# A change to a kernel

A Trainium2 kernel in raw Bass. Each change is traced through the code before it is run; then its result is given, and at the end why.

## The inputs

From the reference program:

~~~python
kernel_name = 'mk_macaron_d2_jaxref_r8_6435d7'
~~~

The reference program's inputs, by name, type and shape:

~~~text
L0_attn_x: float32 [8, 256, 128]
L0_attn_Wq: float32 [4, 128, 128]
L0_attn_bq: float32 [4, 128]
L0_attn_Wk: float32 [4, 128, 128]
L0_attn_bk: float32 [4, 128]
L0_attn_Wv: float32 [4, 128, 128]
L0_attn_bv: float32 [4, 128]
L0_attn_Wo: float32 [4, 128, 128]
L0_attn_bo: float32 [4, 128]
L0_attn_ln1_s: float32 [4, 128]
L0_attn_ln1_b: float32 [4, 128]
L0_attn_W1: float32 [4, 128, 512]
L0_attn_b1: float32 [4, 512]
L0_attn_W2: float32 [4, 512, 128]
L0_attn_b2: float32 [4, 128]
L0_attn_ln2_s: float32 [4, 128]
L0_attn_ln2_b: float32 [4, 128]
L0_ffn_router_w: float32 [8, 128]
L0_ffn_experts_bias: float32 [8]
L0_ffn_w1: float32 [8, 128, 256]
L0_ffn_w3: float32 [8, 128, 256]
L0_ffn_w2: float32 [8, 256, 128]
L0_ffn_sw1: float32 [1, 128, 256]
L0_ffn_sw3: float32 [1, 128, 256]
L0_ffn_sw2: float32 [1, 256, 128]
L1_attn_W_attn: float32 [128, 384]
L1_attn_b_attn: float32 [384]
L1_attn_W_proj: float32 [128, 128]
L1_attn_b_proj: float32 [128]
L1_ffn_gate_w: float32 [8, 128]
L1_ffn_w1: float32 [8, 128, 512]
L1_ffn_w2: float32 [8, 512, 128]
~~~

## The kernel

This version passes the check below. Parts that the changes do not touch are left out, as marked.

~~~python
from contextlib import ExitStack
import concourse.bass as bass
from concourse import mybir
F32 = mybir.dt.float32
F32R = mybir.dt.float32r
BF16 = mybir.dt.bfloat16
U32 = mybir.dt.uint32
I32 = mybir.dt.int32
ALU = mybir.AluOpType
ACT = mybir.ActivationFunctionType
AX = mybir.AxisListType
P = 128
SEQS, SEQ = 8, 256
TOK = SEQS * SEQ
TB = 512
NTB = TOK // TB
TILES = TOK // P
TPB = TB // P
SPB = TB // SEQ
EXP = 8
# ... lines 21 to 28 left out
HEADS, HD = 16, 8
# ... lines 30 to 33 left out
HALF1 = SEQS // 2
UNITS1 = EXP * FT // 2
LAG1, RING1 = 2, 4
ALL0 = NTB * UNITS0
# ... lines 38 to 41 left out
COL = {n: k for k, n in enumerate(PAR_NAMES)}
# ... lines 43 to 51 left out
LN_FFN0, LN_FFN0B, LN_FFN1, LN_ATTN1, LN_FFN1B = range(5)
HALVED = (LN_FFN0, LN_FFN0B, LN_ATTN1)
# ... lines 54 to 63 left out
def a0_count(names, entry):
    def count(name, b):
        return entry + b * len(names) + names.index(name) + 1
# ... lines 67 to 75 left out
class Steps:
    def __init__(self, eng, sem):
        self.eng, self.sem, self.base, self.n = eng, sem, 0, 0
    def did(self, ins):
        self.n += 1
        ins.then_inc(self.sem, 1)
        return self.base + self.n
    def wait(self, mark=None):
        self.eng.wait_ge(self.sem, self.base + self.n if mark is None else mark)
# ... lines 85 to 96 left out
def macaron(nc, a, const, out):
    es = ExitStack()
    with es:
# ... lines 100 to 132 left out
        ln_v = sb("ln_v", [P, NTB, TPB])
        ln_r = sb("ln_r", [P, NTB, TPB])
        ln_t = sb("ln_t", [P, NTB, TPB])
# ... lines 136 to 151 left out
        lg = h1("lg", [P, TILES, EXP])
        mx = h1("mx", [P, TILES, 8])
        ix = h1("ix", [P, TILES, 8], U32)
        ixf = h1("ixf", [P, TILES, 2])
        pr = h1("pr", [P, 2, TILES])
        e21 = h1("e21", [P, TILES])
        oh1 = h1("oh1", [P, TILES, EXP])
        oh2 = h1("oh2", [P, TILES, EXP])
        cwc = h1("cwc", [P, EXP, TILES])
# ... lines 161 to 163 left out
        x_tok = fd("x_tok", [P, TILES, P])
# ... lines 165 to 186 left out
        xt_hi = fe("xt_hi", [P, TILES, P], F32R)
        xt_lo = fe("xt_lo", [P, TILES, P], F32R)
        ysc = Region(fe.at)("ysc", [P, 4, TPB, P])
# ... lines 190 to 197 left out
        oht = Region(oht_at)("oht", [P, 4, TPB, SEQ])
        scm = fe("scm", [P, TILES])
        sce = fe("sce", [P, TILES, EXP])
        scs = fe("scs", [P, TILES])
        scr = fe("scr", [P, TILES])
# ... lines 203 to 208 left out
        gcol = fe("gcol", [P, SEQS, EXP // 2])
        icol = fe("icol", [P, SEQS, EXP // 2])
# ... lines 211 to 217 left out
        bstm = aa("bstm", [P, 2, HG])
        stk = [aa("stk0", [P, 2, HG, TB], F32R), Region(oht_at)("stk1", [P, 2, HG, TB], F32R)]
        hm = aa("hm", [P, 2, TB], F32R)
        vT = aa("vT", [P, TB])
        vaug = [aa("vaug0", [P, TPB, HEADS, 32]), Region(hid_at)("vaug1", [P, TPB, HEADS, 32])]
        ex = aa("ex", [P, SPB, 3, 4, TB])
        smax = aa("smax", [P, 2, 2, 4, HG])
        mneg_r = aa("mneg_r", [P, 2, 2, 4, HG], F32R)
        mneg = aa("mneg", [P, 2, 2, 2, HEADS])
        mT = aa("mT", [2 * HEADS, TB], F32R)
        ot = aa("ot", [P, HG, SEQ])
        orec = aa("orec", [P, 2, HEADS])
        yo = aa("yo", [P, 2, TPB, P])
        yoT_hi = aa("yoT_hi", [P, TB], F32R)
        yoT_lo = aa("yoT_lo", [P, TB], F32R)
        cmask = aa("cmask", [P, TB], BF16)
        ft_ = Region(max(fe.at, aa.at))
        wa_raw = ft_("wa_raw", [P, 4 * P])
        rope = ft_("rope", [P, HG * P + 3])
        ps = es.enter_context(nc.psum_tensor("ps", [P, 8, TB], F32))
        OUT0 = (4, 5, 6, 7)
        LG_BANK, CW_BANK = OUT0[0], OUT0[3]
        cw_dram = nc.dram_tensor("cw_spread", [EXP, TOK], F32, kind="Internal").ap()
        def unit0(n):
            if n < SHARED0:
                return n // HT0, 0, n % HT0
            tb, k = divmod(n - SHARED0, EXP * HT0)
            return tb, 1 + k // HT0, k % HT0
        def last0(tb):
# ... lines 247 to 255 stand in the diff
            half, k = divmod(g, UNITS1)
            return half, k // 2, k % 2
        XT_BANKS = (0, 1, 6, 7)
        OUT_BANK = (3, 3, 3, 7)
        TURN_BANK = (2, 2, 2, 6)
        A0_WO, A0_XC2, A0_VAR, A0_K, A0_Q, A0_V, A0_XC1 = range(7)
        A0_UP = (A0_XC1, 7, A0_K, A0_Q)
        def blk(t, tb):
            return t[:, tb * TB:(tb + 1) * TB] if isinstance(tb, int) else t[:, bass.ds(tb * TB, TB)]
        def at_(i):
            return slice(i, i + 1) if isinstance(i, int) else bass.ds(i, 1)
        x_loaded = [sem(f"x_loaded{t}") for t in range(NTB)]
        par_loaded = sem("par_loaded")
        w0_loaded = [sem(f"w0_loaded{e}") for e in range(3)]
        wb_loaded = sem("wb_loaded")
        a0_in = sem("a0_in")
        a0_matmul = [sem(f"a0_matmul{t}") for t in range(NTB)]
        a0_square = [sem(f"a0_square{t}") for t in range(NTB)]
        a0_scalar = [sem(f"a0_scalar{t}") for t in range(NTB)]
        a0_vector = [sem(f"a0_vector{t}") for t in range(NTB)]
        ident_ready, const_ready = sem("ident_ready"), sem("const_ready")
        pool_step, act_step, dve_step = sem("pool_step"), sem("act_step"), sem("dve_step")
        xT_ready = sem("xT_ready")
        par_ready, centre_ready = sem("par_ready"), sem("centre_ready")
        ln_in = sem("ln_in")
        xc_ready, sq_ready = sem("xc_ready"), sem("sq_ready")
        var_ready, rs_ready = sem("var_ready"), sem("rs_ready")
        y_done = sem("y_done")
        log_done = sem("log_done")
        lxc_ready, lsq_ready, lxc_copied = sem("lxc_ready"), sem("lsq_ready"), sem("lxc_copied")
        lvar_ready, root_ready, spread_ready = sem("lvar_ready"), sem("root_ready"), sem("spread_ready")
# ... lines 287 to 302 left out
        sc_ready, sub_done, sce_done, prb_ready = sem("sc_ready"), sem("sub_done"), sem("sce_done"), sem("prb_ready")
        pT_ready, top_ready, gi_ps = sem("pT_ready"), sem("top_ready"), sem("gi_ps")
# ... lines 305 to 323 left out
        def _(sp):
            xf = a["L0_attn_x"].rearrange("s t d -> (s t) d")
            for t in range(NTB):
                sp.dma_start(x_tok[:, t * TPB:(t + 1) * TPB, :],
# ... lines 328 to 332 left out
            for k, name in enumerate(PAR_NAMES):
# ... lines 334 to 387 left out
            sp.wait_ge(z_ready, NTB * LN_FFN0B + NTB)
# ... lines 389 to 399 left out
            for s in range(SEQS):
                w = slice(s % SPB * SEQ, (s % SPB + 1) * SEQ)
# ... lines 402 to 409 left out
            for t in range(NTB):
                sp.wait_ge(out_copied, t + 1)
                sp.dma_start(of[t * TB:(t + 1) * TB, :].rearrange("(q p) d -> p q d", p=P),
                             z[:, t * TB:(t + 1) * TB].rearrange("p (q d) -> p q d", q=TPB)).then_inc(out_stored, 16)
# ... lines 414 to 416 left out
        def _(pe):
            def norm_parts(u0, src, busy=()):
                o = NTB * TABLED.index(u0 // NTB)
                def xc(tb):
                    pe.wait_ge(ln_in, u0 + tb + 1)
                    for t, what, value in busy:
                        if t == tb:
                            pe.wait_ge(what, value)
                    pe.matmul(ps[:, BANK_XC + tb, :], centre[:], src(tb), start=True, stop=True).then_inc(xc_ready, 1)
                def var(tb):
                    pe.wait_ge(sq_ready, o + tb + 1)
                    if tb >= 2:
                        pe.wait_ge(log_done, o + tb - 1)
                    pe.matmul(ps[:, BANK_VAR + tb % 2, :], mean_w[:], ln_sq[:, tb, :],
                              start=True, stop=True).then_inc(var_ready, 1)
                def rest(made=0):
                    if made == 0:
                        xc(0)
                        made = 1
                    for tb in range(made, NTB):
                        xc(tb)
                        var(tb - made)
                    for tb in range(NTB - made, NTB):
                        var(tb)
                return xc, rest
            def layer_norm(u0, src, busy=()):
                norm_parts(u0, src, busy)[1]()
            def ln_centre(n, tb):
                pe.wait_ge(ln_in, NTB * n + tb + 1)
                pe.matmul(ps[:, LN_BANK[n][tb], :], centre[:], blk(xr, tb), start=True, stop=True).then_inc(lxc_ready, 1)
# ... lines 447 to 453 stand in the diff
                pe.wait_ge(root_ready, later(n, tb))
                pe.wait_ge(lxc_copied, later(n, tb))
                for q in range(TPB):
                    ins = pe.matmul(ps[:, LN_BANK[n][tb], q * P:(q + 1) * P], ln_r[:, tb, q:q + 1].broadcast_to([P, P]), ident[:],
                                    start=True, stop=True)
                ins.then_inc(spread_ready, 1)
            def scores(n, tb):
                pe.wait_ge(lxc_copied, later(n, tb))
                for t in range(tb * TPB, (tb + 1) * TPB):
                    ins = pe.matmul(ps[:, SC1, t * EXP:(t + 1) * EXP], z[:, t * P:(t + 1) * P],
                                    par[:, COL_GW:COL_GW + EXP], start=True, stop=True)
                if tb == NTB - 1:
                    ins.then_inc(sc_ready, 1)
            def ffn0(call, ln):
                u0, U = NTB * ln, call * ALL0
                def logits(tb):
                    pe.wait_ge(z_ready, u0 + tb + 1)
                    for t in range(tb * TPB, (tb + 1) * TPB):
                        ins = pe.matmul(ps[:, LG_BANK, t * EXP:(t + 1) * EXP], z[:, t * P:(t + 1) * P],
                                        par[:, COL_RW:COL_RW + EXP], start=True, stop=True)
                    if tb == NTB - 1:
                        ins.then_inc(lg_ready, 1)
                def weights():
                    pe.wait_ge(cw_ready, call + 1)
                    pe.transpose(ps[:, CW_BANK, 0:P], cwc[:].rearrange("p e t -> p (e t)"), ident[:]).then_inc(cwT_ps, 1)
                def up(n):
                    tb, e, j = unit0(n)
                    if n >= 2:
                        pe.wait_ge(prod_done, U + n - 1)
                    if call == 0 and j == 0 and (e > 0 or n == 0) and tb == 0:
                        if e <= 4:
                            pe.wait_ge(w0_split, e + 1)
                        else:
                            pe.wait_ge(w0_low, e - 4)
                    for b, c in ((0, 0), (2, H0)):
                        w = slice(c + j * P, c + (j + 1) * P)
                        ins = mm3(pe, ps[:, b + n % 2, :], w0_hi[:, e, w], w0_lo[:, e, w], blk(z_hi, tb), blk(z_lo, tb))
                    ins.then_inc(gu_ready, 1)
                def down(n):
                    tb, e, j = unit0(n)
                    pe.wait_ge(flo_done, U + n + 1)
                    if n == SHARED0 - HT0:
                        pe.wait_ge(cwT_ready, call + 1)
                    w = slice(2 * H0 + j * P, 2 * H0 + (j + 1) * P)
                    mm3(pe, ps[:, OUT0[tb], :], w0_hi[:, e, w], w0_lo[:, e, w], fh[:, n % RING0, :], fl[:, n % RING0, :],
                        start=(e == 0 and j == 0), stop=(e == EXP and j == HT0 - 1)).then_inc(w2_done, 1)
                if call == 1:
                    for tb in range(NTB - 1):
                        ln_spread(ln, tb)
                    ln_variance(ln, NTB - 1)
                    pe.wait_ge(z_ready, u0 + 1)
                    up(0)
                    ln_spread(ln, NTB - 1)
                    logits(0)
                else:
                    logits(0)
                    up(0)
                for tb in range(1, NTB):
                    logits(tb)
                for n in range(1, ALL0):
# ... lines 514 to 536 stand in the diff
                pe.wait_ge(wb_loaded, 16 * (5 + NBLK))
                pe.wait_ge(a0_in, NTB)
                def centred(t, bank, n, b):
                    if b < 0:
                        pe.wait_ge(a0_in, t + 1)
                        src = blk(xr, t)
                    else:
                        pe.wait_ge(a0_vector[t], V0(f"res{n}", b))
                        src = blk(res, t)
                    pe.matmul(ps[:, bank, :], centre[:], src, start=True, stop=True).then_inc(a0_matmul[t], 1)
                def variance(t, bank, n, b):
                    pe.wait_ge(a0_scalar[t], S0(f"sq{n}", b))
                    pe.matmul(ps[:, bank, :], mean_w[:], ln_sq[:, t, :], start=True, stop=True).then_inc(a0_matmul[t], 1)
                def qkv(t, b, n):
                    w = wb[:, b, (1, 0, 2)[n] * P:(1, 0, 2)[n] * P + P]
                    pe.matmul(ps[:, (A0_K, A0_Q, A0_V)[n], :], w, blk(z, t), start=True, stop=True).then_inc(a0_matmul[t], 1)
                def project(t, b):
                    pe.wait_ge(a0_vector[t], V0("V1", b))
                    pe.matmul(ps[:, A0_WO, :], wb[:, b, 3 * P:4 * P], dn[:, t % 2, :], start=True, stop=True).then_inc(a0_matmul[t], 1)
                def up(t, bank, b, k):
                    pe.wait_ge(a0_vector[t], V0("z1", b))
                    pe.matmul(ps[:, bank, :], wb[:, b, (4 + k) * P:(5 + k) * P], blk(z, t),
                              start=True, stop=True).then_inc(a0_matmul[t], 1)
                def down(t, b, k):
                    pe.wait_ge(a0_scalar[t], S0(f"g{k}", b))
                    w = slice(4 * P + F1 + k * P, 4 * P + F1 + (k + 1) * P)
                    pe.matmul(ps[:, A0_WO, :], wb[:, b, w], hid[:, k, :],
                              start=(k == 0), stop=(k == FT - 1)).then_inc(a0_matmul[t], 1)
                for period in range(PERIODS):
                    (ta, ba), rb, rc, rd = a0_roles(period)
# ... lines 567 to 609 left out
                for tb in range(NTB - 1):
                    ln_centre(LN_FFN0B, tb)
                for tb in range(NTB - 1):
                    ln_variance(LN_FFN0B, tb)
                for t in range(NTB):
                    pe.wait_ge(a0_vector[t], V0("z2", NBLK - 1))
                ln_centre(LN_FFN0B, NTB - 1)
# ... lines 617 to 621 left out
            def attn1_weights():
                pe.wait_ge(wqkT_done, 1)
                for n, bank in enumerate((X1[1], Y1[0])):
# ... lines 625 to 629 left out
            def ffn1(call, ln):
                u0 = NTB * ln
                n0, G0, E0 = call * SEQS, call * 2 * UNITS1, call * 2 * EXP
                for tb in range(NTB):
                    pe.wait_ge(lxc_copied, later(ln, tb))
                    for q in range(TPB):
                        ins = pe.transpose(ps[:, XT1[tb], q * P:(q + 1) * P], z[:, tb * TB + q * P:tb * TB + (q + 1) * P], ident[:])
                    ins.then_inc(xt_ps, 1)
                pe.wait_ge(prb_ready, call + 1)
                for half in range(2):
                    ins = pe.transpose(ps[0:SEQS * EXP, PT1, half * P:(half + 1) * P],
# ... lines 641 to 643 left out
                for n, t in enumerate((gates, gidx_f)):
                    ins = pe.transpose(ps[:, GI1, n * 64:(n + 1) * 64], t[:].rearrange("r d k -> r (d k)"), ident[0:64, 0:64])
                ins.then_inc(gi_ps, 1)
# ... lines 647 to 665 left out
                def up(g):
                    half, e, p = unit1(g)
                    if e == 0 and p == 0:
                        pe.wait_ge(xg_done, n0 + (half + 1) * HALF1)
# ... lines 670 to 673 left out
                    x = slice(e * TB + half * SEQ, e * TB + (half + 1) * SEQ)
                    for f in range(2):
                        w = slice((2 * p + f) * P, (2 * p + f + 1) * P)
# ... lines 677 to 691 left out
                def outputs(n):
                    pe.wait_ge(ye_done, E0 + (n // HALF1 + 1) * EXP)
# ... lines 694 to 697 left out
                    for q in range(TPB):
                        ins = pe.transpose(ps[:, X1[n % 2], q * P:(q + 1) * P], yt[:, n, q * P:(q + 1) * P], ident[:])
                    ins.then_inc(yT_ps, 1)
                def scatter(n):
# ... lines 702 to 706 left out
                    for q in range(TPB):
                        ins = pe.matmul(ps[:, Y1[tb % 2], s * SEQ:(s + 1) * SEQ], ysc[:, n % 4, q, :], oht[:, n % 4, q, :],
                                        start=(q == 0), stop=(q == TPB - 1))
# ... lines 710 to 718 left out
                for g in range(2 * UNITS1):
# ... lines 720 to 723 left out
                    if half == 0:
                        if k in (1, 2):
                            indices(HALF1 + k - 1)
                        if k in (4, 7, 10, 13):
                            gather(HALF1 + (k - 4) // 3)
                        if k in (4, 7):
                            indices(HALF1 + 2 + (k - 4) // 3)
# ... lines 731 to 741 left out
                scatter(HALF1 - 1)
                for n in range(HALF1, SEQS):
                    outputs(n)
                    if n > HALF1:
                        scatter(n - 1)
                scatter(SEQS - 1)
            def attn1():
                u0 = NTB * LN_ATTN1
                z0 = NTB * HALVED.index(LN_ATTN1)
# ... lines 751 to 754 left out
                def project_in(tb, quad):
                    bank = 4 * quad
                    for k in range(4 * quad, 4 * quad + 4):
                        hg, n = divmod(k, 2)
                        w = slice(hg * P, (hg + 1) * P)
                        mm3(pe, ps[:, bank + k % 4, :], wst_hi[:, n, w], wst_lo[:, n, w], blk(z_hi, tb), blk(z_lo, tb)).then_inc(qk_ready, 1)
                def products(out, s, a_, b_, lo_a, lo_b, width, hgs, stop):
                    for k, hg in enumerate(hgs):
# ... lines 763 to 790 left out
                def outputs(s, hgs):
                    for hg in hgs:
                        for g in range(4):
                            h = 4 * hg + g
                            lo = hg % 2 * SEQ
                            rows = slice(32 * g, 32 * g + 32)
# ... lines 797 to 812 left out
                def values_turned(tb):
                    pe.wait_ge(vT_done, tb + 1)
                    for q in range(TPB):
                        ins = pe.transpose(ps[:, 1, q * P:(q + 1) * P], vT[:, q * P:(q + 1) * P], ident[:])
                    ins.then_inc(vt_ready, 1)
                def turn(tb):
                    pe.wait_ge(yo_done, SPB * (tb + 1))
                    for q in range(TPB):
# ... lines 821 to 830 left out
                for s in range(-1, SEQS + 1):
# ... lines 832 to 851 left out
                    if s >= 1:
                        if s == SEQS:
                            ln_variance(LN_FFN1B, 0)
                            ln_variance(LN_FFN1B, 1)
# ... lines 856 to 903 left out
                    if s == SEQS - 1:
                        ln_centre(LN_FFN1B, 0)
                        ln_centre(LN_FFN1B, 1)
                turn(NTB - 1)
                ln_centre(LN_FFN1B, 2)
                project_out(NTB - 1)
                scores(LN_FFN1B, 0)
                ln_variance(LN_FFN1B, 2)
                ln_centre(LN_FFN1B, NTB - 1)
                scores(LN_FFN1B, 1)
                scores(LN_FFN1B, 2)
                ln_variance(LN_FFN1B, NTB - 1)
                scores(LN_FFN1B, NTB - 1)
            pe.wait_ge(ident_ready, 1)
            for t in range(NTB):
                pe.wait_ge(x_loaded[t], 16)
                for q in range(TPB):
                    ins = pe.transpose(ps[:, XT_BANKS[t], q * P:(q + 1) * P], x_tok[:, t * TPB + q, :], ident[:])
# ... lines 922 to 931 left out
            ffn0(1, LN_FFN0B)
            ffn1(0, LN_FFN1)
            attn1()
            ffn1(1, LN_FFN1B)
            for t in range(NTB):
                pe.wait_ge(ln_in, NTB * (LN_FFN1B + 1) + t + 1)
                for q in range(TPB):
# ... lines 939 to 941 left out
        def _(act):
            own = Steps(act, act_step)
            def norm_parts(u0, which, halves=True):
                o = NTB * TABLED.index(u0 // NTB)
# ... lines 946 to 953 left out
                def high(tb):
                    act.wait_ge(y_done, NTB * HALVED.index(u0 // NTB) + tb + 1)
# ... lines 956 to 979 left out
            def ln_square(n, tb):
                act.wait_ge(lxc_ready, later(n, tb))
                act.activation(ln_sq[:, tb, :], ps[:, LN_BANK[n][tb], :], ACT.Square).then_inc(lsq_ready, 1)
            def ln_copy(n, tb):
                act.wait_ge(lxc_ready, later(n, tb))
                act.copy(blk(z, tb), ps[:, LN_BANK[n][tb], :]).then_inc(lxc_copied, 1)
            def ln_high(n, tb):
                act.wait_ge(y_done, NTB * HALVED.index(n) + tb + 1)
                act.copy(blk(z_hi, tb), blk(z, tb)).then_inc(zh_done, 1)
            def ffn0(call, ln):
                U, W = call * ALL0, call * (ALL0 - SHARED0)
                act.preload_act_table_set("silu_and_others")
                if call == 1:
                    ln_square(ln, NTB - 1)
                    ln_copy(ln, NTB - 1)
                    for tb in range(NTB - 1):
                        ln_high(ln, tb)
                def gate(n):
                    act.wait_ge(gu_ready, U + n + 1)
                    if n >= 2:
                        act.wait_ge(prod_done, U + n - 1)
                    act.activation(fs[:, n % 2, :], ps[:, n % 2, :], ACT.Silu).then_inc(silu_done, 1)
                def high(n):
                    if n < SHARED0:
                        act.wait_ge(prod_done, U + n + 1)
                    else:
                        act.wait_ge(weighed, W + n - SHARED0 + 1)
                    if n >= RING0:
                        act.wait_ge(w2_done, U + n - RING0 + 1)
                    act.copy(fh[:, n % RING0, :], fp[:, n % RING0, :]).then_inc(fhi_done, 1)
                def weigh_two():
                    act.wait_ge(e21_in, call + 1)
                    act.activation(e21[:], e21[:], ACT.Tanh, scale=0.5).then_inc(e21_ready, 1)
                def weights():
                    act.wait_ge(cwT_ps, call + 1)
                    act.copy(cwT[:], ps[:, CW_BANK, 0:P]).then_inc(cwT_ready, 1)
                def split_high(e):
                    act.wait_ge(w0_loaded[2], 16 * W0_LOADS[2])
                    act.copy(w0_hi[:, e, :], w0_raw[:, e, :]).then_inc(w0_hi_ready, 1)
                for n in range(ALL0):
                    gate(n)
                    if call == 1 and n == 0:
                        ln_high(ln, NTB - 1)
                    if n == 1:
# ... lines 1024 to 1040 stand in the diff
            def attn0():
                def column(name, b):
                    return par[:, COL[name] * NBLK + b:COL[name] * NBLK + b + 1]
                def square(t, bank, n, b):
                    act.wait_ge(a0_matmul[t], M0(f"xc{n}", b))
                    act.activation(ln_sq[:, t, :], ps[:, bank, :], ACT.Square).then_inc(a0_scalar[t], 1)
                def root(t, n, b):
                    act.wait_ge(a0_matmul[t], M0(f"var{n}", b))
                    which = 0 if b < 0 else 1
                    act.activation(ln_rs[:, t, :], ps[:, A0_VAR, :], ACT.Ln, bias=eps[:, which:which + 1]).then_inc(a0_scalar[t], 1)
                    act.wait_ge(a0_scalar[t], S0(f"ln{n}", b))
                    act.activation(ln_rs[:, t, :], ln_rs[:, t, :], ACT.Exp, scale=-0.5).then_inc(a0_scalar[t], 1)
                def features(t, b):
                    act.wait_ge(a0_matmul[t], M0("k", b))
                    act.activation(ek[:, t % 2, :], ps[:, A0_K, :], ACT.Exp, bias=column("bk", b)).then_inc(a0_scalar[t], 1)
                    act.wait_ge(a0_matmul[t], M0("q", b))
                    act.activation(eq[:, t % 2, :], ps[:, A0_Q, :], ACT.Exp, bias=column("bq", b)).then_inc(a0_scalar[t], 1)
                def inverse(t, b):
                    act.wait_ge(a0_vector[t], V0("dn1", b))
                    act.activation(zr[:, t % 2, :], dn[:, t % 2, :], ACT.Ln).then_inc(a0_scalar[t], 1)
                    act.wait_ge(a0_scalar[t], S0("ln_z", b))
                    act.activation(zr[:, t % 2, :], zr[:, t % 2, :], ACT.Exp, scale=-1.0).then_inc(a0_scalar[t], 1)
                def gelu1(t, b):
                    act.wait_ge(a0_matmul[t], M0("wo", b))
                    act.activation(a1[:, t % 2, :], ps[:, A0_WO, :], ACT.Gelu_apprx_tanh, scale=-1.0,
                                   bias=column("bo", b)).then_inc(a0_scalar[t], 1)
                def gelu2(t, b):
                    act.wait_ge(a0_scalar[t], S0("gelu1", b))
                    act.activation(a2[:, t % 2, :], a1[:, t % 2, :], ACT.Gelu_apprx_tanh).then_inc(a0_scalar[t], 1)
                def hidden(t, b, k):
# ... lines 1071 to 1110 left out
                for tb in range(NTB - 1):
                    ln_square(LN_FFN0B, tb)
                for tb in range(NTB - 1):
                    ln_copy(LN_FFN0B, tb)
            def ffn1(call, ln):
# ... lines 1116 to 1118 left out
                def turned(tb):
                    t = NTB * call + tb
                    act.wait_ge(xt_ps, t + 1)
                    act.wait_ge(root_ready, later(ln, tb))
                    if tb >= 2:
                        act.wait_ge(xt_done, t - 1)
                    for q in range(TPB):
                        ins = act.activation(xtf[:, tb % 2, q * P:(q + 1) * P], ps[:, XT1[tb], q * P:(q + 1) * P], ACT.Copy,
# ... lines 1127 to 1129 left out
                    act.copy(xt_hi[:, tb * TPB:(tb + 1) * TPB, :], xtf[:, tb % 2, :].rearrange("p (q d) -> p q d", d=P)).then_inc(xth_done, 1)
# ... lines 1131 to 1145 left out
                def attn1_high():
                    act.wait_ge(wa_loaded, 16 * 3)
                    act.wait_ge(wa_ps, 2)
                    for n, bank in enumerate((X1[1], Y1[0])):
                        own.did(act.copy(wst_hi[:, n, :], ps[:, bank, :]))
                    own.did(act.copy(wvp_hi[:].rearrange("p n c -> p (n c)"), wa_raw[:, 2 * P:]))
                    own.wait()
                    act.sem_inc(wst_done, 1)
                def gated(n):
# ... lines 1155 to 1157 left out
                    for q in range(TPB):
                        ins = act.activation(ysc[:, n % 4, q, :], ps[:, X1[n % 2], q * P:(q + 1) * P], ACT.Copy, scale=gcol[:, n, q:q + 1])
# ... lines 1160 to 1165 left out
                for n in range(HALF1):
                    gathered(n)
                for g in range(2 * UNITS1):
                    half, k = divmod(g, UNITS1)
                    gelu(g)
                    if half == 0:
                        if k < EXP // 2:
                            split_high(EXP // 2 + k)
                        if k in (4, 7, 10, 13):
                            gathered(HALF1 + (k - 4) // 3)
# ... lines 1176 to 1180 left out
                for n in range(HALF1, SEQS):
                    gated(n)
            def attn1():
# ... lines 1184 to 1211 left out
                for s in range(-1, SEQS + 1):
# ... lines 1213 to 1230 left out
                    if s == SEQS - 1:
                        ln_square(LN_FFN1B, 0)
                        ln_square(LN_FFN1B, 1)
                        ln_copy(LN_FFN1B, 0)
                        ln_copy(LN_FFN1B, 1)
                turn(NTB - 1)
                ln_square(LN_FFN1B, 2)
                ln_copy(LN_FFN1B, 2)
                ln_square(LN_FFN1B, NTB - 1)
                ln_copy(LN_FFN1B, NTB - 1)
# ... lines 1241 to 1248 left out
            ffn0(1, LN_FFN0B)
            ffn1(0, LN_FFN1)
            attn1()
            ffn1(1, LN_FFN1B)
            for t in range(NTB):
                act.wait_ge(outT_ready, t + 1)
                act.copy(z[:, t * TB:(t + 1) * TB], ps[:, t, :]).then_inc(out_copied, 1)
        @block.vector
        def _(dve):
            own = Steps(dve, dve_step)
            def halves(hi, lo, src):
                own.did(dve.tensor_copy(hi, src))
                own.wait()
                return dve.tensor_tensor(lo, src, f32(hi), ALU.subtract)
            def layer_norm(u0):
                o = NTB * TABLED.index(u0 // NTB)
                def normal(tb):
                    dve.wait_ge(rs_ready, o + tb + 1)
                    dve.tensor_tensor(blk(z, tb), ps[:, BANK_XC + tb, :], ln_rs[:, tb, :], ALU.mult).then_inc(y_done, 1)
                    dve.wait_ge(y_done, zh0 + tb + 1)
                def low(tb):
                    dve.wait_ge(zh_done, zh0 + tb + 1)
                    dve.tensor_tensor(blk(z_lo, tb), blk(z, tb), f32(blk(z_hi, tb)), ALU.subtract).then_inc(z_ready, 1)
                zh0 = NTB * HALVED.index(u0 // NTB)
                for tb in range(NTB):
                    normal(tb)
                    if tb >= 1:
                        low(tb - 1)
                low(NTB - 1)
# ... lines 1278 to 1284 stand in the diff
                own.wait()
                for step in range(ROOT_STEPS):
                    own.did(dve.tensor_tensor(t, r, r, ALU.mult))
                    own.wait()
                    own.did(dve.scalar_tensor_tensor(out=t, in0=t, scalar=-0.5, in1=v, op0=ALU.mult, op1=ALU.mult))
                    own.wait()
                    ins = dve.scalar_tensor_tensor(out=r, in0=t, scalar=1.5, in1=r, op0=ALU.add, op1=ALU.mult)
                    if step < ROOT_STEPS - 1:
                        own.did(ins)
                        own.wait()
                ins.then_inc(root_ready, last + 1 - first)
            def ln_scale(n, tb):
                dve.wait_ge(spread_ready, later(n, tb))
                dve.tensor_tensor(blk(z, tb), ps[:, LN_BANK[n][tb], :], blk(z, tb), ALU.mult).then_inc(y_done, 1)
            def ln_low(n, tb):
                dve.wait_ge(zh_done, NTB * HALVED.index(n) + tb + 1)
                dve.tensor_tensor(blk(z_lo, tb), blk(z, tb), f32(blk(z_hi, tb)), ALU.subtract).then_inc(z_ready, 1)
            def ffn0(call, ln):
                U, W = call * ALL0, call * (ALL0 - SHARED0)
                out_done = a0_in if call == 0 else ln_in
                full = [P, TILES, EXP]
                def best():
                    dve.wait_ge(lg_ready, call + 1)
                    own.did(dve.tensor_tensor(lg[:], ps[:, LG_BANK, 0:TILES * EXP].rearrange("p (t e) -> p t e", e=EXP),
                                              bias_e[:, None, :].broadcast_to(full), ALU.add))
                    own.wait()
                    for t in range(TILES):
                        own.did(dve.max(mx[:, t, :], lg[:, t, :]))
                    own.wait()
                    dve.tensor_tensor(e21[:], mx[:, :, 0], mx[:, :, 1], ALU.subtract).then_inc(e21_in, 1)
# ... lines 1315 to 1317 left out
                def choose():
                    own.wait()
# ... lines 1320 to 1323 left out
                    own.wait()
# ... lines 1325 to 1327 left out
                    own.wait()
                    for n, oh in ((0, oh1), (1, oh2)):
                        own.did(dve.tensor_tensor(oh[:], oh[:], pr[:, n, :, None].broadcast_to(full), ALU.mult))
                    own.wait()
# ... lines 1332 to 1344 left out
                def add(tb):
                    dve.wait_ge(w2_done, U + last0(tb) + 1)
                    dve.scalar_tensor_tensor(out=blk(xr, tb), in0=ps[:, OUT0[tb], :], scalar=0.5, in1=blk(xr, tb),
# ... lines 1348 to 1366 left out
                places(0, TILES // 2)
                product(2)
                places(TILES // 2, TILES)
                product(3)
                choose()
                for n in range(4, ALL0):
# ... lines 1373 to 1375 left out
                    if call == 0 and n in W0_EARLY:
                        split(1 + W0_EARLY.index(n))
                    if n - LAG0 - 2 in LAST0:
                        add(LAST0.index(n - LAG0 - 2))
                add(NTB - 1)
                if call == 1:
                    ln_root(LN_FFN1, 0, NTB - 1)
            def attn0():
# ... lines 1384 to 1410 left out
                def features(t, b):
# ... lines 1412 to 1418 left out
                    for s in range(SPB):
                        w, n = slice(s * SEQ, (s + 1) * SEQ), t * SPB + s
# ... lines 1421 to 1430 left out
                    for s in range(SPB):
                        w, n = slice(s * SEQ, (s + 1) * SEQ), t * SPB + s
                        dve.tensor_scalar(dn[:, i, w], qq[:, i, w], ksum[:, n:n + 1], EPS_Z, ALU.mult,
                                          ALU.add).then_inc(a0_vector[t], 1)
                def sums(t, b):
                    dve.wait_ge(a0_matmul[t], M0("v", b))
                    for s in range(SPB):
                        w, n = slice(s * SEQ, (s + 1) * SEQ), t * SPB + s
# ... lines 1439 to 1441 left out
                def value(t, b):
# ... lines 1443 to 1449 left out
                    for s in range(SPB):
                        w, n = slice(s * SEQ, (s + 1) * SEQ), t * SPB + s
# ... lines 1452 to 1479 left out
            def ffn1(call, ln):
                n0, G0, E0 = call * SEQS, call * 2 * UNITS1, call * 2 * EXP
                full = [P, TILES, EXP]
                dve.wait_ge(sc_ready, call + 1)
                dve.wait_ge(root_ready, later(ln, NTB - 1))
                own.did(dve.tensor_tensor(sce[:], ps[:, SC1, 0:TILES * EXP].rearrange("p (t e) -> p t e", e=EXP),
                                          ln_r[:].rearrange("p b q -> p (b q)")[:, :, None].broadcast_to(full), ALU.mult))
                own.wait()
                own.did(dve.tensor_reduce(scm[:], sce[:], AX.X, ALU.max))
                own.wait()
                dve.tensor_tensor(sce[:], sce[:], scm[:, :, None].broadcast_to(full), ALU.subtract).then_inc(sub_done, 1)
                dve.wait_ge(sce_done, call + 1)
                own.did(dve.tensor_reduce(scs[:], sce[:], AX.X, ALU.add))
                own.wait()
                own.did(dve.reciprocal(scr[:], scs[:]))
                own.wait()
                for half in range(2):
                    ins = dve.tensor_tensor(prb[:, half, :, :], sce[:].rearrange("p (n h) e -> p h n e", h=2)[:, half],
                                            scr[:].rearrange("p (n h) -> p h n", h=2)[:, half, :, None].broadcast_to([P, SEQS, EXP]),
                                            ALU.mult)
                    if half == 0:
                        own.did(ins)
                own.wait()
                ins.then_inc(prb_ready, 1)
                dve.wait_ge(pT_ready, call + 1)
                own.did(dve.tensor_copy(tk[:, 0, :], ps[0:SEQS * EXP, PT1, 0:SEQ]))
                for r in range(CAP // 8):
                    w = slice(8 * r, 8 * r + 8)
                    own.wait()
                    own.did(dve.max(gates[:, 0, w], tk[:, r % 2, :]))
                    own.wait()
                    own.did(dve.max_index(gidx[:, w], gates[:, 0, w], tk[:, r % 2, :]))
                    if r < CAP // 8 - 1:
                        own.did(dve.match_replace(tk[:, (r + 1) % 2, :], gates[:, 0, w], tk[:, r % 2, :], -1.0))
                own.wait()
                own.did(dve.tensor_copy(gates[:, 1, :], gates[:, 0, :]))
                own.did(dve.tensor_copy(gidx_f[:], gidx[:, None, :].broadcast_to([SEQS * EXP, 2, CAP])))
                own.wait()
# ... lines 1518 to 1529 stand in the diff
                        dve.wait_ge(xg_ps, n0 + n - 1)
                    for half in range(2):
                        ins = dve.tensor_scalar(onehot[:, n % 2, half, :], ps[:, X1[n % 2], :], iota_p[:, half:half + 1], None, ALU.is_equal)
                        if half == 0:
                            own.did(ins)
                    ins.then_inc(oh_done, 1)
                def output(n):
                    half, e = divmod(n, EXP)
                    dve.wait_ge(hw2_done, G0 + 2 * n + 2)
                    dve.tensor_scalar(yt[:, half * HALF1:(half + 1) * HALF1, e * CAP:(e + 1) * CAP],
                                      ps[:, OUT1[n % 2], 0:SEQ].rearrange("p (n k) -> p n k", k=CAP), 0.5, None,
                                      ALU.mult).then_inc(ye_done, 1)
                def attn1_turned():
                    dve.wait_ge(wa_ps, 1)
                    dve.tensor_copy(wqkT[:].rearrange("p n c -> p (n c)"), ps[:, X1[0], 0:2 * P]).then_inc(wqkT_done, 1)
                def attn1_halves():
                    dve.wait_ge(wst_done, 1)
                    for n, bank in enumerate((X1[1], Y1[0])):
                        own.did(dve.tensor_tensor(wst_lo[:, n, :], ps[:, bank, :], f32(wst_hi[:, n, :]), ALU.subtract))
                    own.did(dve.tensor_tensor(wvp_lo[:].rearrange("p n c -> p (n c)"), wa_raw[:, 2 * P:],
                                              f32(wvp_hi[:]).rearrange("p n c -> p (n c)"), ALU.subtract))
                    own.did(dve.tensor_copy(bst[:].rearrange("p n h -> p (n h)"), ps[:, Y1[1], 0:2 * HG]))
                    own.wait()
                    for n in range(2):
                        own.did(dve.tensor_scalar(bstm[:, n, :], bst[:, n, :], rope[:, HG * P + n:HG * P + n + 1], None, ALU.mult))
                    own.did(dve.tensor_scalar(bst[:, 1, :], bst[:, 1, :], rope[:, HG * P + 2:HG * P + 3], None, ALU.add))
                    own.wait()
                    dve.sem_inc(wa_done, 1)
                def places(n):
                    if n >= 4:
                        dve.wait_ge(scat_ready, n0 + n - 3)
                    for q in range(TPB):
                        ins = dve.tensor_scalar(oht[:, n % 4, q, :], iota_t[:], icol[:, n, q:q + 1], None, ALU.is_equal)
                        if q < TPB - 1:
                            own.did(ins)
                    ins.then_inc(oht_done, 1)
# ... lines 1566 to 1573 stand in the diff
                select(6)
                output(1)
                output(2)
                select(7)
                for n in range(3, EXP):
                    output(n)
                if call == 0:
                    attn1_turned()
                places(0)
                if call == 0:
                    attn1_halves()
                output(EXP)
                places(1)
                output(EXP + 1)
                places(2)
                places(3)
                output(EXP + 2)
                output(EXP + 3)
                places(4)
                output(EXP + 4)
                places(5)
                add(0)
                output(EXP + 5)
                output(EXP + 6)
                places(6)
                output(EXP + 7)
                places(7)
                for tb in range(1, NTB):
                    add(tb)
            def attn1():
                layer_norm(NTB * LN_ATTN1)
                def normalise(s):
# ... lines 1606 to 1608 left out
                    own.wait()
# ... lines 1610 to 1625 left out
                def maximum(s, k, n):
                    dve.wait_ge(s_ready, 3 * s + n + 1)
                    bank = 4 if k == 1 else 0
                    hgs = slice(0, HG) if k == 0 else slice(2 * k - 2, 2 * k)
# ... lines 1630 to 1632 left out
                def maxima(s):
# ... lines 1634 to 1637 left out
                    own.wait()
                    own.did(dve.tensor_copy(mneg[:, s % 2, :, 0, :], hi))
                    own.wait()
# ... lines 1641 to 1668 left out
                ln_root(LN_FFN1B, 0, NTB - 1)
# ... lines 1670 to 1676 left out
            own.wait()
# ... lines 1678 to 1680 left out
            own.wait()
# ... lines 1682 to 1684 left out
            ffn0(1, LN_FFN0B)
            ffn1(0, LN_FFN1)
            attn1()
            ffn1(1, LN_FFN1B)
        @block.gpsimd
        def _(pool):
            own = Steps(pool, pool_step)
            own.did(pool.memset(ident[:], 0.0))
            own.wait()
# ... lines 1694 to 1697 left out
            for n, v in enumerate((EPS_OUT, EPS_IN, EPS_Z)):
                own.did(pool.memset(eps[:, n:n + 1], v))
            own.wait()
# ... lines 1701 to 1703 left out
            own.wait()
# ... lines 1705 to 1708 left out
            own.wait()
# ... lines 1710 to 1714 left out
            own.wait()
            pool.sem_inc(const_ready, 1)
            def ffn0(call):
                U = call * ALL0
                for n in range(ALL0):
# ... lines 1720 to 1723 left out
                    if call == 0 and n in W0_LATE:
                        e = 5 + W0_LATE.index(n)
                        pool.wait_ge(w0_hi_ready, W0_LATE.index(n) + 1)
                        pool.tensor_tensor(w0_lo[:, e, :], w0_raw[:, e, :], f32(w0_hi[:, e, :]), ALU.subtract).then_inc(w0_low, 1)
            def ffn1(call):
                def turned(tb):
                    pool.wait_ge(xtf_done, NTB * call + tb + 1)
                    pool.wait_ge(xth_done, NTB * call + tb + 1)
                    w = slice(tb * TPB, (tb + 1) * TPB)
# ... lines 1733 to 1747 left out
                for n in range(HALF1):
# ... lines 1749 to 1751 left out
                for n in range(HALF1, SEQS):
                    gathered(n)
            def attn1_masks():
                pool.wait_ge(ln_in, NTB * LN_ATTN1 + NTB)
                own.did(pool.memset(cmask[:], 0.0))
                own.wait()
                own.did(pool.affine_select(out=cmask[:], in_=cmask[:], pattern=[[0, TB // P], [-1, P]],
                                           compare_op=ALU.is_ge, fill=NEG, base=0, channel_multiplier=1))
                own.wait()
                pool.sem_inc(cmask_done, 1)
                for v in vaug:
                    own.did(pool.memset(v[:], 0.0))
                    own.wait()
                    own.did(pool.memset(v[:, :, :, HD:HD + 1], 1.0))
                own.wait()
# ... lines 1767 to 1786 left out
def _const():
# ... lines 1788 to 1792 left out
    for h in range(HEADS):
        hg, g = divmod(h, 4)
        for part in range(PARTS):
            for m in range(HD // 2):
                even, odd = h * HD + 2 * m, h * HD + 2 * m + 1
                to = hg * P + 32 * g + HD * part + 2 * m
                c[even, to], c[odd, to] = cos[h, m], -sin[h, m]
                c[odd, to + 1], c[even, to + 1] = cos[h, m], sin[h, m]
# ... lines 1801 to 1811 left out
def kernel(**inputs):
# ... lines 1813 to 1822 left out
    for i, (shape, dtype) in enumerate(_OUTS):
# ... lines 1824 to 1828 left out
~~~

## The check

Each version is built for the chip and then run in the instruction-level simulator with its race detector on. The run must end, and the outputs must be finite and agree with the reference within bounds. A version can fail by a data race, a semaphore race, a deadlock, NaN or inf, wrong values, a read of memory that it has not written, or a refusal by the build. The simulator fills memory that was never written with NaN and refuses most reads of bytes that still belong to an earlier tile.

## Change 1, to the kernel above

~~~diff
--- before.py
+++ after.py
@@ -247,9 +247,10 @@
             return SHARED0 + (tb + 1) * EXP * HT0 - 1
         LAST0 = [last0(tb) for tb in range(NTB)]
         H1, OUT1, X1, Y1 = (0, 1), (2, 3), (4, 5), (6, 7)
-        XT1, SC1, PT1, GI1 = (5, 6, 7, 0), 4, 1, 2
+        XT1, SC1, PT1, GI1 = (6, 7, 0, 1), 4, 3, 2
         LN_BANK = {LN_FFN0B: (4, 5, 6, 7), LN_FFN1: OUT0, LN_FFN1B: (0, 1, 3, 5)}
-        LN_VAR = {LN_FFN0B: 3, LN_FFN1: 2, LN_FFN1B: 2}
+        LN_VAR = {LN_FFN0B: 3, LN_FFN1: OUT0[1], LN_FFN1B: 2}
+        VAR_AT = TILES * EXP
         def later(n, tb):
             return NTB * sorted(LN_BANK).index(n) + tb + 1
         def unit1(g):
@@ -447,7 +448,7 @@
             def ln_variance(n, tb):
                 pe.wait_ge(lsq_ready, later(n, tb))
                 for q in range(TPB):
-                    c = tb * TPB + q
+                    c = VAR_AT + tb * TPB + q
                     ins = pe.matmul(ps[:, LN_VAR[n], c:c + 1], ln_sq[:, tb, q * P:(q + 1) * P], mean_w[:, 0:1], start=True, stop=True)
                 ins.then_inc(lvar_ready, 1)
             def ln_spread(n, tb):
@@ -514,23 +515,23 @@
                     up(n)
                     if n >= LAG0:
                         down(n - LAG0)
+                    if call == 1:
+                        if n - 8 in LAST0[:NTB - 1]:
+                            ln_centre(LN_FFN1, LAST0.index(n - 8))
+                        if n - 11 in LAST0[:NTB - 1]:
+                            scores(LN_FFN1, LAST0.index(n - 11))
+                        if n - 11 == LAST0[1]:
+                            pe.wait_ge(lxc_copied, later(LN_FFN1, 1))
+                            ln_variance(LN_FFN1, 0)
+                            ln_variance(LN_FFN1, 1)
+                        if n - 11 == LAST0[2]:
+                            ln_variance(LN_FFN1, 2)
                     if n == LAG0 + 1:
                         weights()
                 for n in range(ALL0 - LAG0, ALL0):
                     down(n)
-                    if call == 1 and n == ALL0 - 4:
-                        ln_centre(LN_FFN1, 0)
-                        ln_centre(LN_FFN1, 1)
-                    if call == 1 and n == ALL0 - 3:
-                        ln_centre(LN_FFN1, 2)
-                    if call == 1 and n == ALL0 - 2:
-                        ln_variance(LN_FFN1, 0)
-                        ln_variance(LN_FFN1, 1)
                 if call == 1:
-                    ln_variance(LN_FFN1, 2)
                     ln_centre(LN_FFN1, NTB - 1)
-                    for tb in range(NTB - 1):
-                        scores(LN_FFN1, tb)
                     ln_variance(LN_FFN1, NTB - 1)
                     scores(LN_FFN1, NTB - 1)
             def attn0():
@@ -1024,17 +1025,15 @@
                         weigh_two()
                     if n >= 1:
                         high(n - 1)
+                    if call == 1 and n - 9 in LAST0[:NTB - 1]:
+                        ln_square(LN_FFN1, LAST0.index(n - 9))
+                        ln_copy(LN_FFN1, LAST0.index(n - 9))
                     if n == LAG0 + 1:
                         weights()
                     if call == 0 and n in W0_LATE:
                         split_high(5 + W0_LATE.index(n))
                 high(ALL0 - 1)
                 if call == 1:
-                    ln_square(LN_FFN1, 0)
-                    ln_square(LN_FFN1, 1)
-                    ln_square(LN_FFN1, 2)
-                    for tb in range(NTB - 1):
-                        ln_copy(LN_FFN1, tb)
                     ln_square(LN_FFN1, NTB - 1)
                     ln_copy(LN_FFN1, NTB - 1)
                     act.preload_act_table_set(LN_EXP)
@@ -1278,7 +1277,7 @@
             def ln_root(n, first, last):
                 v, r, t = (x[:, first:last + 1, :] for x in (ln_v, ln_r, ln_t))
                 dve.wait_ge(lvar_ready, later(n, last))
-                own.did(dve.tensor_scalar(v, ps[:, LN_VAR[n], first * TPB:(last + 1) * TPB].rearrange("p (b q) -> p b q", q=TPB),
+                own.did(dve.tensor_scalar(v, ps[:, LN_VAR[n], VAR_AT + first * TPB:VAR_AT + (last + 1) * TPB].rearrange("p (b q) -> p b q", q=TPB),
                                           EPS_OUT, None, ALU.add))
                 own.wait()
                 own.did(dve.tensor_scalar(r.bitcast(I32), v.bitcast(I32), -0.5, ROOT_SEED, ALU.mult, ALU.add))
@@ -1518,12 +1517,13 @@
                 sh = [SEQS * EXP, EXP, CAP]
                 dve.tensor_tensor(blockd[:], gidx_f[:, 0:1, :].broadcast_to(sh), m8[:, :, None].broadcast_to(sh),
                                   ALU.mult).then_inc(top_ready, 1)
-                dve.wait_ge(gi_ps, call + 1)
-                for odd in range(2):
-                    r = slice(64 * odd, 64 * odd + 64)
-                    for k, t in enumerate((gcol, icol)):
-                        own.did(dve.tensor_copy(t[r, :, :], ps[r, GI1, k * 64:(k + 1) * 64].rearrange("p (n q o) -> p n q o", q=EXP // 2, o=2)[:, :, :, odd]))
-                own.wait()
+                def columns():
+                    dve.wait_ge(gi_ps, call + 1)
+                    for odd in range(2):
+                        r = slice(64 * odd, 64 * odd + 64)
+                        for k, t in enumerate((gcol, icol)):
+                            own.did(dve.tensor_copy(t[r, :, :], ps[r, GI1, k * 64:(k + 1) * 64].rearrange("p (n q o) -> p n q o", q=EXP // 2, o=2)[:, :, :, odd]))
+                    own.wait()
                 def select(n):
                     dve.wait_ge(ib_ready, n0 + n + 1)
                     if n >= 2:
@@ -1566,8 +1566,11 @@
                 def add(tb):
                     dve.wait_ge(scat_ready, n0 + SPB * (tb + 1))
                     dve.tensor_tensor(blk(xr, tb), ps[:, Y1[tb % 2], :], blk(xr, tb), ALU.add).then_inc(ln_in, 1)
-                for n in range(HALF1):
-                    select(n)
+                select(0)
+                select(1)
+                columns()
+                select(2)
+                select(3)
                 select(4)
                 select(5)
                 output(0)
~~~

### Trace

1. Hunks in order.
- Constants: XT1 (5,6,7,0) to (6,7,0,1), PT1 1 to 3, LN_VAR[LN_FFN1] bank 2 to OUT0[1] = 5, new VAR_AT = TILES*EXP = 16*8 = 128.
- `ln_variance`: columns c become 128..143.
- PE `ffn0`, call 1: centre, scores and variance of LN_FFN1 move from the tail into the unit loop (banks 4 to 7; ln_in, lxc_copied, lsq_ready).
- ACT `ffn0`: ln_square/ln_copy of blocks 0..2 move into the loop (ln_sq, z).
- DVE `ln_root`: reads columns 128..143.
- DVE `ffn1`: the gcol/icol copies become `columns()`, called after select(1).

2. Does every reader of the variance follow the new address? The writer uses `ps[:, LN_VAR[n], c:c + 1]` with c = 128+tb*4+q; the reader uses `VAR_AT + first * TPB:VAR_AT + (last + 1) * TPB`. For first 0, last 3 both give 128..143, inside a 512-column bank. The other two norms keep banks 3 and 2 and only shift columns. In attn0 the printed bank 3 writes (A0_K) cover all 512 columns, so the shift exposes nothing new there. For bank 2 at the end of attn1 some writers are left out; TURN_BANK writes cover the bank, and turn(3) uses bank 6.

3. Is bank 5 free for the LN_FFN1 variance? Shared units open accumulations in all of banks 4..7 early, and block tb's last down is LAST0[tb]. Variance is first written at n = LAST0[1]+11, after `pe.wait_ge(lxc_copied, later(LN_FFN1, 1))`. ln_centre(1) had filled bank 5 after waiting for ln_in from add(1), so accumulation 1 is finished and read. ACT issues square(1) and then copy(1); ScalarE is strict FIFO, so copy(1)'s completion covers both reads. Later downs go to banks 6 and 7 only. Each start=True clears has_written bits of bank 5 alone, not data (the Trainium skill, PSUM page), and no group is open there.

4. Scores now run in bank 4 during the loop. scores(0) at LAST0[0]+11 waits lxc_copied of block 0, whose centre lay in bank 4. scores(1..3) write columns 32.., 64.., 96..127 of the same bank. No down targets bank 4 after LAST0[0]. scores(0) no longer follows variance(0), but that wait on lsq_ready is covered by the FIFO argument of step 3. Variance needs ln_sq, not PSUM, so overwriting bank 4 costs it nothing.

5. Can the loop stall? DVE runs add(tb) at n = LAST0+LAG0+2. PE waits for it at LAST0+8, with up(LAST0+8) already issued. This is satisfiable when LAG0 is at most 6. The value of LAG0 is left out; the removed `n == ALL0 - 4` inside `range(ALL0 - LAG0, ALL0)` shows only that it is at least 4. At LAG0 = 5 the add sits at +7, needing product(+7), silu(+7), up(+7): all issued. ACT's square at +9 follows gate(+9), whose up comes after PE's centre at +8. PE's scores at +11 need ACT iteration +9, where high(+8) needs product or weighing of +8, which PE has fed. No cycle appears.

6. Do the trips exist? The last block spans 8*HT0 units, so LAST0[2]+11 is at most ALL0-1 only if HT0 is 2 or more. HT0 is left out; the j loops suit 2. With 2: SHARED0 = 8, LAST0 = 23, 39, 55, 71, ALL0 = 72. Centres at 31, 47, 63; ACT at 32, 48, 64; scores at 34, 50, 66. All lie inside range(1, 72). Block 3 stays in the tail. Counts later(2, tb) = 5..8 (lxc, lsq, lvar) rise in order 0,1,2,3 on each queue, and those of LN_FFN0B are all raised before unit 1.

7. Who still reads z or ln_sq when ACT overwrites them mid-loop? The units read z_hi and z_lo. Logits read z on PE before unit 1, and ln_copy waits on lxc_ready from a later PE matmul, which completes in program order. DVE's ln_low read is covered by PE's z_ready wait before logits(tb). ln_sq's former reader, ln_variance(LN_FFN0B), is likewise earlier on PE. The placement of these buffers is left out. Square and Copy are cheap filler functions in every table set, so silu's set serves.

8. XT1. In call 0 transposes of block 0 go to bank 6, which held centre(2), with a wait only for block 0's copy. The question is closed by the preceding `scores(LN_FFN1, NTB - 1)`, which waits for all four copies. Banks 0 and 1 held gate products; down(ALL0-1) waited flo_done for the last unit. Bank 5, being read by ln_root, is now avoided; the next writer there is an index broadcast that depends on top_ready or work after it, behind the root on DVE. Its exact wait is left out. In call 1 bank 6 was turn(3), consumed before project_out(3); bank 7 was project_out(3), consumed before ln_in; bank 1 was centre(1), copied.

9. Reuse after the turns. H1[0] = 0 formerly needed turned(3) read, and now needs turned(2); bank 1 needs turned(3), and up(1) follows up(0), whose ordering had to cover turned(3) already. Banks 6 and 7 now need turned(0) and turned(1) rather than 1 and 2, so the demand is weaker. PT1 = 3 is read by the first tk copy, long before OUT1[1] is written.

10. `columns()` reads bank 2 later. Could PE overwrite it? OUT1[0] = 2 is written by down, after up(0), which waits `xg_done, n0 + (half + 1) * HALF1` = n0+4. That needs sequence 3 gathered, hence select(3), which follows columns() and its own.wait. Gather's bank line is left out; gathers also run inside the unit loop, where H1, OUT1 and X1 are occupied, leaving Y1. gi_ps is raised by PE before the indices, so waiting after select(1) cannot block: select(0) and select(1) need no column data.

11. Readers of the moved data: places(n) reads icol on DVE after columns(). gated(n) reads gcol after yT_ps, which needs ye_done from output(), also after columns(). Both are ordered.

12. Weighing: no fault follows from the printed lines. The riskiest access is the variance written into bank 5 mid-loop, closed by the wait on lxc_copied for block 1. What remains is LAG0, HT0 and the hidden gather and layout lines. The forecast is a pass.

Verdict before the run: it passes the check (chance of passing: 83 in 100).

### Result

The version passed the check. It also gave the right result on a Trainium2 chip.

## Why change 1 passed

A near version failed with a data race:

~~~text
PsumBankConflict: PSUM bank conflict (core 0): DVE READ(ps) and the earlier PE WRITE(ps) both use PSUM bank 4, partitions 0-31, and nothing orders them: the earlier instruction is PE instruction #1692 and engine DVE is only synchronized with PE instructions through #1688.
Prior Instruction I-2843 :  PE Matmult out=[dt.float32@ps_set+2168:[[4096, 128], [1, 8]]] in=[dt.float32@par_53_set+64:[[72, 128], [1, 8]], dt.float32@z_50_set+1920:[[2048, 128], [1, 128]]] start_tensor_calc=True stop_tensor_calc=True tile_size=(128, 128) tile_position=(0, 0)  update:S[sc_ready]++1
[cut]
~~~

From that version to this one:

~~~diff
--- before.py
+++ after.py
@@ -248,7 +248,7 @@
         LAST0 = [last0(tb) for tb in range(NTB)]
         H1, OUT1, X1, Y1 = (0, 1), (2, 3), (4, 5), (6, 7)
-        XT1, SC1, PT1, GI1 = (5, 6, 7, 0), 4, 1, 2
+        XT1, SC1, PT1, GI1 = (6, 7, 0, 1), 4, 3, 2
         LN_BANK = {LN_FFN0B: (4, 5, 6, 7), LN_FFN1: OUT0, LN_FFN1B: (0, 1, 3, 5)}
-        LN_VAR = {LN_FFN0B: 3, LN_FFN1: SC1, LN_FFN1B: 2}
+        LN_VAR = {LN_FFN0B: 3, LN_FFN1: OUT0[1], LN_FFN1B: 2}
         VAR_AT = TILES * EXP
         def later(n, tb):
@@ -521,5 +521,10 @@
                         if n - 11 in LAST0[:NTB - 1]:
                             scores(LN_FFN1, LAST0.index(n - 11))
-                            ln_variance(LN_FFN1, LAST0.index(n - 11))
+                        if n - 11 == LAST0[1]:
+                            pe.wait_ge(lxc_copied, later(LN_FFN1, 1))
+                            ln_variance(LN_FFN1, 0)
+                            ln_variance(LN_FFN1, 1)
+                        if n - 11 == LAST0[2]:
+                            ln_variance(LN_FFN1, 2)
                     if n == LAG0 + 1:
                         weights()
~~~

The easiest place to break is the tail of `ffn0`, call 1. `ln_variance(LN_FFN1, NTB - 1)` raises `lvar_ready`, DVE's `ln_root` then reads the variance bank, and PE goes on to `scores(LN_FFN1, NTB - 1)` with no wait for that read.

`LN_FFN1: OUT0[1]` puts the variance in bank 5, while the scores stay in SC1 = 4. `XT1 = (6, 7, 0, 1)` keeps the following transposes off bank 5.

The near version had `LN_FFN1: SC1`. Its message names a PE write at ps+2168 = 4*512 + 120, eight columns, updating `sc_ready`: tile 15 of the last scores. DVE was synchronized only through PE #1688, and #1692 is four matmuls later, one per tile of that call. The read is likely the first `tensor_scalar` of `ln_root`. Columns 120..127 and 128..143 are disjoint, yet the message counts by bank and partitions. The PSUM page gives the same rule, bank × quadrant. The kernel before the change used bank 2 for this variance.

Bank 5 also held block 1's output and centred data, so `pe.wait_ge(lxc_copied, later(LN_FFN1, 1))`, or the same wait inside the `scores(LN_FFN1, 1)` just before it, must precede the first variance write. No run shows its absence.

The trace in hindsight. The forecast was right. Step 3 decided most of it, closing the early write into bank 5, and step 8 noted that the transposes avoid the bank being read by `ln_root`.

The gap is the tail pair. Step 4 places all scores in bank 4 and step 8 uses `scores(LN_FFN1, NTB - 1)` only for its wait. Neither asks whether it runs beside `ln_root`, which is where the near version failed.

Steps 5 and 6 rested on unprinted LAG0 and HT0, step 7 on unprinted placement, and steps 8 to 10 partly on unprinted waits and the gather bank. The pass settles that the loop does not stall and that no race was reported at the next writers of banks 5 and 2.

To carry over. When a PSUM result moves to another bank, list what the producing engine writes after the semaphore that releases the reader and before anything orders it after that read, and check that none of it falls in the reader's bank and quadrants, even at disjoint columns. Check also that the bank's earlier contents were read before the first new write.
